# Attention phase, tensor engine: max-finding matmuls spread through each key block between the score and product matmuls

A Trainium2 kernel in raw Bass, reviewed for correctness before it was run.

## The reference

~~~python
import numpy as np
import jax
import jax.numpy as jnp
def _softmax(x, axis=-1):
    return jax.nn.softmax(x, axis=axis)
def _gelu(x):
    return jax.nn.gelu(x, approximate=True)
def _silu(x):
    return jax.nn.silu(x)
def _sigmoid(x):
    return jax.nn.sigmoid(x)
def _layernorm(x, axis=-1, eps=1e-05):
    m = jnp.mean(x, axis=axis, keepdims=True)
    v = jnp.var(x, axis=axis, keepdims=True)
    return (x - m) / jnp.sqrt(v + eps)
def _scatter_add(tgt, idx, src, axis=0):
    return tgt.at[idx].add(src)
def _segment_sum(src, seg, n):
    return jax.ops.segment_sum(src, seg, n)
kernel_name = 'mk_macaron_d1_jaxref_r4_9c28f5'
def setup_inputs(seed: int=0):
    np.random.seed(seed)
    _w = jnp.asarray
    def _L0_attn_setup():
        import jax, jax.numpy as jnp
        import numpy as np
        E = 256
        HID = 256
        H = 16
        D = HID // H
        ROPE_BASE = 10000.0
        def _rope(t):
            S = t.shape[2]
            inv_freq = 1.0 / ROPE_BASE ** (jnp.arange(0, D, 2, dtype=jnp.float32) / D)
            ang = jnp.arange(S, dtype=jnp.float32)[:, None] * inv_freq[None, :]
            cos, sin = (jnp.cos(ang), jnp.sin(ang))
            t1, t2 = (t[..., 0::2], t[..., 1::2])
            r1 = t1 * cos - t2 * sin
            r2 = t1 * sin + t2 * cos
            return jnp.stack([r1, r2], axis=-1).reshape(t.shape).astype(t.dtype)
        key = jax.random.key(seed)
        ks = jax.random.split(key, 7)
        sc_in = 1.0 / np.sqrt(E)
        sc_hid = 1.0 / np.sqrt(HID)
        return {'x': jax.random.normal(ks[0], (2, 512, E), dtype=jnp.float32), 'Wq': jax.random.normal(ks[1], (HID, E), dtype=jnp.float32) * sc_in, 'Wk': jax.random.normal(ks[2], (HID, E), dtype=jnp.float32) * sc_in, 'Wv': jax.random.normal(ks[3], (HID, E), dtype=jnp.float32) * sc_in, 'bv': jax.random.normal(ks[4], (HID,), dtype=jnp.float32) * sc_in, 'Wo': jax.random.normal(ks[5], (E, HID), dtype=jnp.float32) * sc_hid, 'bo': jax.random.normal(ks[6], (E,), dtype=jnp.float32) * sc_hid}
    _L0_attn_in = _L0_attn_setup()
    def _L0_ffn_setup():
        import jax, jax.numpy as jnp
        import numpy as np
        import math
        BETA = 0.9
        THRESHOLD = 1.0
        NUM_STEPS = 5
        ALPHA = 2.0
        @jax.custom_vjp
        def spike_fn(u):
            return (u > 0).astype(u.dtype)
        def _spike_fwd(u):
            return (spike_fn(u), u)
        def _spike_bwd(u, g):
            s = jnp.pi / 2.0 * ALPHA * u
            return (g * (ALPHA / 2.0) / (1.0 + s * s),)
        spike_fn.defvjp(_spike_fwd, _spike_bwd)
        key = jax.random.key(seed)
        k1, k2, k3 = jax.random.split(key, 3)
        n_embd = 256
        x = jax.random.normal(k1, (4, 512, n_embd), dtype=jnp.float32)
        W_fc = jax.random.normal(k2, (4 * n_embd, n_embd), dtype=jnp.float32) / math.sqrt(n_embd)
        W_proj = jax.random.normal(k3, (n_embd, 4 * n_embd), dtype=jnp.float32) / math.sqrt(4 * n_embd)
        return {'x': x, 'W_fc': W_fc, 'W_proj': W_proj}
    _L0_ffn_in = _L0_ffn_setup()
    _d = {'L0_attn_x': _L0_attn_in['x'], 'L0_attn_Wq': _L0_attn_in['Wq'], 'L0_attn_Wk': _L0_attn_in['Wk'], 'L0_attn_Wv': _L0_attn_in['Wv'], 'L0_attn_bv': _L0_attn_in['bv'], 'L0_attn_Wo': _L0_attn_in['Wo'], 'L0_attn_bo': _L0_attn_in['bo'], 'L0_ffn_W_fc': _L0_ffn_in['W_fc'], 'L0_ffn_W_proj': _L0_ffn_in['W_proj']}
    _x0 = _d['L0_attn_x']
    _d['L0_attn_x'] = jax.random.normal(jax.random.fold_in(jax.random.key(seed), 1), (2, 2048, 256), dtype=_x0.dtype)
    del _x0
    return _d
def reference(L0_attn_x, L0_attn_Wq, L0_attn_Wk, L0_attn_Wv, L0_attn_bv, L0_attn_Wo, L0_attn_bo, L0_ffn_W_fc, L0_ffn_W_proj):
    def _L0_attn_ref(x, Wq, Wk, Wv, bv, Wo, bo):
        import jax, jax.numpy as jnp
        import numpy as np
        E = 256
        HID = 256
        H = 16
        D = HID // H
        ROPE_BASE = 10000.0
        def _rope(t):
            S = t.shape[2]
            inv_freq = 1.0 / ROPE_BASE ** (jnp.arange(0, D, 2, dtype=jnp.float32) / D)
            ang = jnp.arange(S, dtype=jnp.float32)[:, None] * inv_freq[None, :]
            cos, sin = (jnp.cos(ang), jnp.sin(ang))
            t1, t2 = (t[..., 0::2], t[..., 1::2])
            r1 = t1 * cos - t2 * sin
            r2 = t1 * sin + t2 * cos
            return jnp.stack([r1, r2], axis=-1).reshape(t.shape).astype(t.dtype)
        B, S, _ = x.shape
        scale = 1.0 / np.sqrt(D)
        q = jnp.einsum('bse,he->bsh', x, Wq).reshape(B, S, H, D).transpose(0, 2, 1, 3)
        k = jnp.einsum('bse,he->bsh', x, Wk).reshape(B, S, H, D).transpose(0, 2, 1, 3)
        v = (jnp.einsum('bse,he->bsh', x, Wv) + bv).reshape(B, S, H, D).transpose(0, 2, 1, 3)
        q = _rope(q)
        k = _rope(k)
        scores = jnp.einsum('bhsd,bhtd->bhst', q, k) * scale
        causal = jnp.triu(jnp.ones((S, S), dtype=bool), k=1)
        scores = jnp.where(causal, -jnp.inf, scores)
        probs = jax.nn.softmax(scores, axis=-1)
        out = jnp.einsum('bhst,bhtd->bhsd', probs, v)
        out = out.transpose(0, 2, 1, 3).reshape(B, S, HID)
        return jnp.einsum('bsh,eh->bse', out, Wo) + bo
    def _L0_ffn_ref(x, W_fc, W_proj):
        import jax, jax.numpy as jnp
        import numpy as np
        import math
        BETA = 0.9
        THRESHOLD = 1.0
        NUM_STEPS = 5
        ALPHA = 2.0
        @jax.custom_vjp
        def spike_fn(u):
            return (u > 0).astype(u.dtype)
        def _spike_fwd(u):
            return (spike_fn(u), u)
        def _spike_bwd(u, g):
            s = jnp.pi / 2.0 * ALPHA * u
            return (g * (ALPHA / 2.0) / (1.0 + s * s),)
        spike_fn.defvjp(_spike_fwd, _spike_bwd)
        h = jnp.square(jax.nn.relu(jnp.einsum('bsd,fd->bsf', x, W_fc)))
        y = jnp.einsum('bsf,df->bsd', h, W_proj)
        def step(mem, _):
            reset = jax.lax.stop_gradient(spike_fn(mem - THRESHOLD))
            mem_new = BETA * mem + y - reset * THRESHOLD
            spk = spike_fn(mem_new - THRESHOLD)
            return (mem_new, spk)
        mem0 = jnp.zeros_like(y)
        _, spks = jax.lax.scan(step, mem0, None, length=NUM_STEPS)
        return jnp.sum(spks, axis=0) / NUM_STEPS
    x = L0_attn_x
    x = x + 0.5 * _L0_ffn_ref(_layernorm(x, axis=-1), L0_ffn_W_fc, L0_ffn_W_proj)
    x = x + _L0_attn_ref(_layernorm(x, axis=-1), L0_attn_Wq, L0_attn_Wk, L0_attn_Wv, L0_attn_bv, L0_attn_Wo, L0_attn_bo)
    x = x + 0.5 * _L0_ffn_ref(_layernorm(x, axis=-1), L0_ffn_W_fc, L0_ffn_W_proj)
    return x
_drawn_inputs = setup_inputs
def setup_inputs(seed=0):
    import zlib
    import numpy as np
    out = dict(_drawn_inputs(seed))
    spreads = {}
    factors = {}
    for name, (base, spread) in spreads.items():
        noise = np.random.default_rng([zlib.crc32(name.encode()), seed]).standard_normal(out[name].shape)
        drawn = base * np.exp(spread * noise) if base else spread * noise
        out[name] = jnp.asarray(drawn.astype(out[name].dtype))
    for name, factor in factors.items():
        out[name] = (out[name] * factor).astype(out[name].dtype)
    return out
~~~

## The kernel before

This version passed the check below.

Parts that the change does not touch are left out, as marked.

~~~python
import concourse.bass as bass
from concourse import mybir
from contextlib import ExitStack
F32 = mybir.dt.float32
F32R = mybir.dt.float32r
BF16 = mybir.dt.bfloat16
ALU = mybir.AluOpType
ACT = mybir.ActivationFunctionType
AX = mybir.AxisListType
P = 128
E = 256
EC = E // P
F = 1024
FC = F // P
B = 2
S = 2048
TOK = B * S
CH = 512
T = CH // P
NC = TOK // CH
H = 16
D = 16
G = 4
NG = H // G
EPS = 1e-5
BETA = 0.9
THRESHOLD = 1.0
STEPS = 5
HB = 3
LAG = 2
QS, KS = (0, 0, 1, 1, 0, 2), (0, 1, 0, 1, 2, 0)
NT = len(QS)
KR = NT * D
KC = KR + 3
NEG = -3.0e38
def ffn_phase(nc, first, src, dst, w, io):
    tag = "a" if first else "c"
    with ExitStack() as ctx:
        def sb(name, shape, dt=F32):
            return ctx.enter_context(nc.sbuf_tensor(f"{name}_{tag}", shape, dt))
        def pb(name, shape, dt=F32):
            return ctx.enter_context(nc.psum_tensor(f"{name}_{tag}", shape, dt))
        def sem(name):
            return ctx.enter_context(nc.semaphore(f"{name}_{tag}"))
        PN = 3 * E if first else E
# ... lines 46 to 62 left out
        if first:
# ... lines 64 to 71 left out
            staged = [rest[:, :, :].rearrange("p t n -> p (t n)"), qk[:, :, :].rearrange("p t n -> p (t n)"),
                      rq[:, 0:3, :].rearrange("p t n -> p (t n)")]
        else:
            ain = sb("ain", [P, T, E])
            xb = sb("xb", [P, T, E])
# ... lines 77 to 88 left out
        if first:
            names += ["mid_" + n for n in norm_steps]
            names += ["res_in", "qk_done", "qk_evac", "v_done", "v_evac", "v_out", "rope_mul", "rope_done",
                      "p0_done", "p1_done", "rest_done", "p2_done", "fill_done", "fill_evac", "qkT_out"]
        else:
            names += ["a_in", "a_T", "a_hi", "a_evac", "o_done", "xb_done", "x2_done", "kept", "res_done"]
        s = {n: sem(n) for n in names}
        passed = [sem("passed_pool"), sem("passed_dve")]
        CONSTS = 16 * (4 if first else 2)
        SP = 3 * (STEPS - 1) + 1
        def rows(ap, c):
            return ap[bass.ds(c * CH, CH), :].rearrange("(t p) e -> p t e", p=P)
        def pipeline(eng, body):
            lo, hi, end = (3, NC - 1, NC + 2) if first else (2, NC - 1, NC + 1)
            def at(it, n):
                body(it, n + 1 < NC, n < NC, 1 <= n <= NC, first and n >= 2)
# ... lines 105 to 112 left out
        def _(sp):
            sp.dma_start(ident[:, :], w["ident"]).then_inc(s["const_in"], 16)
            sp.dma_start(bias[:, :], w["bv" if first else "bo"].partition_broadcast(P)).then_inc(s["const_in"], 16)
            if first:
                for tab, name in ((cosb, "cos"), (sinb, "sin")):
# ... lines 118 to 120 left out
            if not first:
                sp.dma_start(ain[:, :, :], rows(io["attn"], 0)).then_inc(s["a_in"], 16)
            for st, name in zip(staged, ("up", "down", "qkv" if first else "o")):
                m = w[name]
                sp.dma_start(st.rearrange("p (c n) -> p c n", n=m.shape[1]), m.rearrange("(c p) n -> p c n", p=P))\
                  .then_inc(s["w_in"], 16)
            def body(it, pre, ffn, post, tail):
                if pre:
                    if first:
                        sp.wait_ge(s["pre_norm"], it + 1)
                    else:
                        sp.wait_ge(s["xb_done"], it + 1)
                        sp.wait_ge(s["a_T"], it + 1)
# ... lines 134 to 232 left out
        def _(dve):
# ... lines 234 to 263 left out
            def spikes(c, k0, k1):
                for k in range(k0, k1):
                    step, what = (k - 1) // 3, (k - 1) % 3
                    cur, sign, above = (y, 1.0, ALU.is_gt) if step == 0 else (mem[:, (step - 1) % 2], -1.0, ALU.is_lt)
                    cur = cur[:, :, :] if step == 0 else cur
                    if k == 0:
                        dve.wait_ge(s["y_evac"], c + 1)
# ... lines 271 to 278 left out
                    elif what == 1:
                        dve.scalar_tensor_tensor(out=mem[:, step % 2], in0=cur, scalar=sign * THRESHOLD,
                                                 in1=part[:, :, :], op0=above, op1=ALU.subtract)\
                           .then_inc(s["spike"], 1)
                    else:
                        dve.scalar_tensor_tensor(out=count[:, :, :], in0=mem[:, step % 2], scalar=-THRESHOLD,
                                                 in1=count[:, :, :], op0=ALU.is_lt, op1=ALU.add)\
                           .then_inc(s["spike"], 1)
            def sum_(c):
                dve.wait_ge(s["count_T"], c + 1)
                if first:
                    dve.wait_ge(s["res_in"], 16 * (c + 1))
                else:
                    dve.wait_ge(s["res_done"], c + 1)
                dve.wait_ge(s["sum_out"], 16 * c)
# ... lines 294 to 303 left out
            def body(it, pre, ffn, post, tail):
                j = it - 2
                for f in range(FC):
# ... lines 307 to 314 left out
                    if first:
# ... lines 316 to 334 left out
                        if post and f == 6:
                            low("mid", it - 1, mT_hi, mT_lo)
                    else:
                        if post and f < 5:
                            spikes(it - 1, 3 * f, min(3 * f + 3, SP))
# ... lines 340 to 361 left out
            if first:
                dve.wait_ge(s["x_in"], 16)
                norm_stats("pre", 0, xin, stats, mv, ln)
                norm("pre", 0, xin, xn, mv, ln)
            else:
                low("a", 0, mT_hi, mT_lo)
                attn_sum(0)
# ... lines 369 to 373 left out
        def _(pool):
# ... lines 375 to 423 left out
            if first:
                pool.wait_ge(s["w_lo"], 3)
            else:
                add_bias(0)
            pipeline(pool, body)
        @block.tensor
        def _(pe):
# ... lines 431 to 497 left out
            def body(it, pre, ffn, post, tail):
# ... lines 499 to 518 left out
                if pre:
                    pe.wait_ge(s["pre_norm"], it + 2)
                    if first:
                        pe.wait_ge(s["mid_evac"], it)
                    else:
                        pe.wait_ge(s["a_evac"], it + 2)
                    turn(xn, "pre_T")
# ... lines 526 to 533 left out
                if first and post:
# ... lines 535 to 545 left out
                    for t in range(T):
                        if t < 2:
                            if tail:
                                pe.wait_ge(s["fill_evac"], 6 * j + 5 + t)
                        else:
                            pe.wait_ge(s["qk_evac"], T * m + t - 1)
                        if t == 0:
# ... lines 553 to 566 left out
def attention_phase(nc, w, io):
    with ExitStack() as ctx:
        def sb(name, shape, dt=F32):
            return ctx.enter_context(nc.sbuf_tensor(name, shape, dt))
        def pb(name, shape, dt=F32):
            return ctx.enter_context(nc.psum_tensor(name, shape, dt))
        def sem(name):
            return ctx.enter_context(nc.semaphore(name))
        KB = S // P
        NJ = S // CH
        PAIRS = B * NG // 2
        PBUF = 4
        VW = 32
        qT = [sb(f"qT{p}", [P, NJ, G, CH], BF16) for p in range(2)]
        kT = [sb(f"kT{p}", [P, G, S], BF16) for p in range(2)]
        v_in = [sb(f"v_in{p}", [P, KB, G * D]) for p in range(2)]
        v_w = [sb(f"v_w{p}", [P, KB, G, VW]) for p in range(2)]
# ... lines 584 to 592 left out
        att = sb("att", [P, T, G * D])
        s_ps = [pb(f"s_ps{p}", [P, 2, CH]) for p in range(2)]
        m_ps = pb("m_ps", [P, 2, CH])
        o_ps = pb("o_ps", [P, CH])
# ... lines 597 to 599 left out
        vs_in = [sem(f"vs_in{p}") for p in range(2)]
        v_ready, s_done, exp_done, diag_done, pv_done = (sem(n) for n in (
            "v_ready", "s_done", "exp_done", "diag_done", "pv_done"))
        max_done, max_read, neg_done, neg_step, neg_turned, neg_out, shift_in = (sem(n) for n in (
            "max_done", "max_read", "neg_done", "neg_step", "neg_turned", "neg_out", "shift_in"))
# ... lines 605 to 608 left out
        def step_no(n, j):
            return NJ * n + j
        def exp_units(n, j, i):
            return 80 * n + 4 * j * (j + 1) + 2 * i
        def key_blocks(n, j, i):
            return 40 * n + 2 * j * (j + 1) + i
        SLOTS = NJ * (NJ + 1) * T // 2
        UNITS = [(j, t, h, k, CH if k < j else P * (t + 1))
                 for j in range(NJ) for t in range(T) for h in range(G) for k in range(j + 1)]
        MAX_FROM, MAX_TO = -18, 21
        def place_units():
            cost = [u[4] + 110 for u in UNITS]
            room = []
            for s in range(MAX_FROM, MAX_TO):
                j, b = [(j, b) for j in range(NJ) for b in range(T * j + T)][s % SLOTS]
                room.append(1 + T - max(0, b - T * j))
            slots, done, full, u = {}, 0, 0, 0
            for s, r in zip(range(MAX_FROM, MAX_TO), room):
                full += r * sum(cost) / sum(room)
                slots[s] = []
                while u < len(UNITS) and (done + cost[u] / 2 <= full):
                    slots[s].append(u)
                    done += cost[u]
                    u += 1
            assert u == len(UNITS)
            return slots
        unit_slots = place_units()
        found = [max(s for s in unit_slots for u in unit_slots[s] if UNITS[u][0] == m) for m in range(NJ)]
        TURN, OUT = 1, 2
        turn_slots = {f + TURN: m for m, f in enumerate(found)}
        out_slots = {f + OUT: m for m, f in enumerate(found)}
        SUM = 3
        sum_slots = [2 * j * (j + 1) + SUM for j in range(NJ)]
        def due(slots, s):
            return [(ahead, slots[x]) for ahead, x in ((0, s), (1, s - SLOTS)) if x in slots]
        def turns_before_sum(j):
            return sum(x <= sum_slots[j] for x in turn_slots) + sum(SLOTS + x <= sum_slots[j] for x in turn_slots)
        def sums_before_turn(m):
            x = found[m] + TURN
            return sum(y < x for y in sum_slots) - sum(y >= x + SLOTS for y in sum_slots) - 1
        LOADS = 16 * NT * (NJ + 1)
        FREE_P, FREE_S, FREE_M = PBUF, 2, 2
# ... lines 651 to 653 left out
        def preceding(dn, j):
            return (dn, j - 1) if j else (dn - 1, NJ - 1)
        def exists(i, dn):
            return not isinstance(i, int) or 2 * i + dn < B * NG
        def steps(eng, body):
# ... lines 659 to 669 left out
        block = ctx.enter_context(nc.Block())
        @block.sync
        def _(sp):
            sp.dma_start(ident[:, :], w["ident"]).then_inc(const_in, 16)
            sp.dma_start(mask[:, :], w["mask"]).then_inc(const_in, 16)
            def load(i, dn, terms):
                tok, row = place(i, dn)
                p = dn % 2
                for m in terms:
                    q, k = (io["qkT"][a, bass.ds(row + first, G * D), bass.ds(tok, S)] for a, first in
                            ((QS[m], 0), (KS[m], E)))
                    for j in range(NJ):
                        sp.dma_start(qT[p][D * m:D * (m + 1), j, :, :],
                                     q[:, j * CH:(j + 1) * CH].rearrange("(h d) t -> d h t", d=D))\
                          .then_inc(qk_in[p], 16)
                    sp.dma_start(kT[p][D * m:D * (m + 1), :, :], k.rearrange("(h d) t -> d h t", d=D))\
                      .then_inc(qk_in[p], 16)
                    if m == 0:
                        sp.dma_start(v_in[p][:, :, :], io["v"][bass.ds(tok, S), bass.ds(row, G * D)]
                                     .rearrange("(k p) n -> p k n", p=P)).then_inc(vs_in[p], 16)
            def shift(i, dn, j):
                n = 2 * i + dn
                sp.wait_ge(neg_out, step_no(n, j) + 1)
                for a in range(3):
                    sp.dma_start(qT[dn % 2][KR + a:KR + a + 1, j, :, :],
                                 shiftT[a * G * T:(a + 1) * G * T, :]).then_inc(shift_in, 16)
            def body(i, dn, j, final):
                n = 2 * i + dn
                if j < 3 and exists(i, dn + 1):
                    if j == 0 and (dn > 0):
                        sp.wait_ge(s_done, exp_units(n, 0, 0))
                        sp.wait_ge(v_ready, n)
                    load(i, dn + 1, (2 * j, 2 * j + 1))
                for b in range(T * j + T):
                    if b == SUM and (dn, j) != (0, 0):
                        store(i, *preceding(dn, j))
                    for ahead, m in due(out_slots, key_blocks(0, j, b)):
                        if exists(i, dn + ahead):
                            shift(i, dn + ahead, m)
                if final:
                    store(i, dn, j)
            def store(i, dn, j):
                tok, row = place(i, dn)
                sp.wait_ge(att_done, step_no(2 * i + dn, j) + 1)
                sp.dma_start(io["attn"][bass.ds(tok + j * CH, CH), bass.ds(row, G * D)]
                             .rearrange("(t p) n -> p t n", p=P), att[:, :, :]).then_inc(att_out, 16)
            load(0, 0, range(NT))
            for x in range(MAX_FROM, 0):
                if x in out_slots:
                    shift(0, 0, out_slots[x])
            steps(sp, body)
            sp.wait_ge(att_out, 16 * NJ * B * NG)
        @block.gpsimd
        def _(pool):
            for p in range(2):
                pool.memset(kT[p][KR:KC, :, :], 1.0).then_inc(ones_ok, 1)
                pool.wait_ge(ones_ok, 3 * p + 1)
                pool.memset(v_w[p][:, :, :, :], 0.0).then_inc(ones_ok, 1)
                pool.wait_ge(ones_ok, 3 * p + 2)
                pool.memset(v_w[p][:, :, :, D:D + 1], 1.0).then_inc(ones_ok, 1)
                pool.wait_ge(ones_ok, 3 * p + 3)
            def body(i, dn, j, final):
                n = 2 * i + dn
                for a in range(T):
                    pool.wait_ge(exp_done, FREE_S + exp_units(n, j, T * j + a + 1))
                    tile = probs[:, (T * j + a) % PBUF, :, P * a:P * (a + 1)]
                    pool.sem_inc(passed, 1)
                    pool.affine_select(out=tile, in_=tile, compare_op=ALU.is_ge, fill=0.0, base=0,
                                       pattern=[[0, G], [1, P]], channel_multiplier=-1).then_inc(diag_done, 1)
            steps(pool, body)
        @block.scalar
        def _(act):
            act.sem_inc(exp_done, FREE_S)
            act.wait_ge(const_in, 32)
            act.activation(identb[:, :], ident[:, :], ACT.Copy).then_inc(const_ok, 1)
            act.activation(maskb[:, :], mask[:, :], ACT.Copy).then_inc(const_ok, 1)
            def widen(i, dn):
                act.wait_ge(vs_in[dn % 2], 16 * (i + dn // 2 + 1))
                act.activation(v_w[dn % 2][:, :, :, 0:D].rearrange("p k h d -> p (k h) d"),
                               v_in[dn % 2][:, :, :].rearrange("p k (h d) -> p (k h) d", d=D), ACT.Copy)\
                    .then_inc(v_ready, 1)
            def read_sum(i, dn, j):
                n = 2 * i + dn
                act.wait_ge(pv_done, FREE_P + key_blocks(n, j, T * j + T))
                act.wait_ge(o_turned, step_no(n, j))
                act.activation(osum[:, :], o_ps[:, :], ACT.Copy).then_inc(o_read, 1)
            def body(i, dn, j, final):
                n = 2 * i + dn
                for b in range(T * j + T):
                    off = max(0, b - T * j) * P
                    act.wait_ge(pv_done, key_blocks(n, j, b) + 1)
                    for hp in range(2):
                        act.wait_ge(s_done, exp_units(n, j, b) + hp + 1)
                        act.activation(probs[:, b % PBUF, 2 * hp:2 * hp + 2, off:CH], s_ps[hp][:, :, off:CH], ACT.Exp)\
                           .then_inc(exp_done, 1)
                    if b == 1 and (dn, j) != (0, 0):
                        read_sum(i, *preceding(dn, j))
                if j == 1 and exists(i, dn + 1):
                    widen(i, dn + 1)
                if final:
                    read_sum(i, dn, j)
            act.wait_ge(ones_ok, 6)
            widen(0, 0)
            steps(act, body)
        @block.vector
        def _(dve):
            dve.sem_inc(max_read, FREE_M)
            dve.memset(negparts[:, :, :], 0.0).then_inc(neg_zero, 1)
            dve.wait_ge(neg_zero, 1)
            def unit(i, dn, u):
                n = 2 * i + dn
                j, t, h, k, width = UNITS[u]
                dve.wait_ge(max_done, len(UNITS) * n + u + 1)
                dve.tensor_reduce(maxes[:, h, t, k:k + 1], m_ps[:, u % 2, 0:width], AX.X, ALU.max)\
                   .then_inc(max_read, 1)
            def negate(i, dn, j):
                n = 2 * i + dn
                t = step_no(n, j)
                dve.wait_ge(max_read, FREE_M + len(UNITS) * n + 8 * (j + 1) * (j + 2))
                dve.tensor_reduce(negmax[:, :], maxes[:, :, :, 0:j + 1].rearrange("p h t k -> p (h t) k"), AX.X,
                                  ALU.max, negate=True).then_inc(neg_step, 1)
                dve.wait_ge(neg_step, 4 * t + 1)
                wait(dve, neg_turned, t)
                dve.tensor_copy(negparts[:, 0, :], negmax[:, :]).then_inc(neg_step, 1)
                dve.wait_ge(neg_step, 4 * t + 2)
                dve.tensor_tensor(negrest[:, :], negmax[:, :], negparts[:, 0, :], ALU.subtract).then_inc(neg_step, 1)
                dve.wait_ge(neg_step, 4 * t + 3)
                dve.tensor_copy(negparts[:, 1, :], negrest[:, :]).then_inc(neg_step, 1)
                dve.wait_ge(neg_step, 4 * t + 4)
                dve.tensor_tensor(negparts[:, 2, :], negrest[:, :], negparts[:, 1, :], ALU.subtract).then_inc(neg_done, 1)
            def send(i, dn, j):
                t = step_no(2 * i + dn, j)
                dve.wait_ge(neg_turned, t + 1)
                wait(dve, shift_in, 48 * t)
                dve.tensor_copy(shiftT[:, :], t_ps[:, 0:P // 2].bitcast(BF16)[0:3 * G * T, :]).then_inc(neg_out, 1)
            def normalise(i, dn, j):
                n = 2 * i + dn
                t = step_no(n, j)
                dve.wait_ge(o_turned, t + 1)
                sums = t_ps[:, :].rearrange("p (g w) -> p g w", w=VW)
                dve.reciprocal(denom[:, :].unsqueeze(2), sums[:, :, D:D + 1]).then_inc(denom_done, 1)
                dve.wait_ge(denom_done, t + 1)
                dve.wait_ge(att_out, 16 * t)
                dve.tensor_tensor(att[:, :, :].rearrange("p t (h d) -> p (t h) d", d=D), sums[:, :, 0:D],
                                  denom[:, :].unsqueeze(2).broadcast_to([P, T * G, D]), ALU.mult)\
                   .then_inc(att_done, 1)
            def slot(i, dn, x, ahead):
                for u in unit_slots.get(x, []):
                    unit(i, dn + ahead, u)
                    if u + 1 == len(UNITS) or UNITS[u + 1][0] > UNITS[u][0]:
                        negate(i, dn + ahead, UNITS[u][0])
                if x in out_slots:
                    send(i, dn + ahead, out_slots[x])
            def body(i, dn, j, final):
                for b in range(T * j + T):
                    x = key_blocks(0, j, b)
                    slot(i, dn, x, 0)
                    if exists(i, dn + 1):
                        slot(i, dn, x - SLOTS, 1)
                    if b == SUM and (dn, j) != (0, 0):
                        normalise(i, *preceding(dn, j))
                if final:
                    normalise(i, dn, j)
            for x in range(MAX_FROM, 0):
                slot(0, 0, x, 0)
            steps(dve, body)
        @block.tensor
        def _(pe):
            pe.sem_inc(pv_done, FREE_P)
            def find(i, dn, u):
                n = 2 * i + dn
                j, t, h, k, width = UNITS[u]
                if u == 0:
                    pe.wait_ge(qk_in[dn % 2], LOADS * (i + dn // 2 + 1))
                pe.wait_ge(max_read, len(UNITS) * n + u + 1)
                q = qT[dn % 2][0:KR, j, h, t * P:(t + 1) * P]
                mm = pe.matmul(m_ps[:, u % 2, 0:width], q, kT[dn % 2][0:KR, h, k * CH:k * CH + width],
                               start=True, stop=(k < j))
                if k == j:
                    mm = pe.matmul(m_ps[:, u % 2, width - P:width], identb[:, :], maskb[:, :], start=False, stop=True)
                mm.then_inc(max_done, 1)
            def turn_max(i, dn, j):
                n = 2 * i + dn
                wait(pe, att_done, NJ * n + sums_before_turn(j))
                wait(pe, neg_out, step_no(n, j))
                pe.wait_ge(neg_done, step_no(n, j) + 1)
                pe.transpose(t_ps[:, 0:P // 2].bitcast(BF16), negparts[:, :, :].rearrange("p a c -> p (a c)"),
                             identb[:, :]).then_inc(neg_turned, 1)
            def turn_sum(i, dn, j, final=False):
                n = 2 * i + dn
                wait(pe, att_done, step_no(n, j))
                turned = NJ * (n + (j + 1) // NJ) + turns_before_sum((j + 1) % NJ)
                if exists(i, dn + 1):
                    pe.wait_ge(neg_out, turned)
                else:
                    pe.wait_ge(neg_out, min(turned, NJ * B * NG))
                pe.wait_ge(o_read, step_no(n, j) + 1)
                for t in range(T):
                    mm = pe.transpose(t_ps[:, t * P:(t + 1) * P], osum[:, t * P:(t + 1) * P], ident[:, :])
                mm.then_inc(o_turned, 1)
            def scores(i, dn, j, b):
                n = 2 * i + dn
                off = max(0, b - T * j) * P
                if b == 0:
                    pe.wait_ge(shift_in, 48 * (step_no(n, j) + 1))
                for hp in range(2):
                    pe.wait_ge(exp_done, exp_units(n, j, b) + hp + 1)
                    for h in range(2):
                        mm = pe.matmul(s_ps[hp][:, h, off:CH], kT[dn % 2][0:KC, 2 * hp + h, b * P:(b + 1) * P],
                                       qT[dn % 2][0:KC, j, 2 * hp + h, off:CH], start=True, stop=True)
                    mm.then_inc(s_done, 1)
            def products(i, dn, j, b):
                n = 2 * i + dn
                off = max(0, b - T * j) * P
                if b == 0:
                    pe.wait_ge(o_read, step_no(n, j))
                    if j == 0:
                        pe.wait_ge(v_ready, n + 1)
                if b < T * j:
                    pe.wait_ge(exp_done, FREE_S + exp_units(n, j, b + 1))
                else:
                    pe.wait_ge(diag_done, T * step_no(n, j) + b - T * j + 1)
                for h in range(G):
                    mm = pe.matmul(o_ps[VW * h:VW * (h + 1), off:CH], v_w[dn % 2][:, b, h, :],
                                   probs[:, b % PBUF, h, off:CH], start=(b == 0), stop=(b == T * j + T - 1))
                mm.then_inc(pv_done, 1)
            def body(i, dn, j, final):
                last = T * j + T
                for b in range(last):
                    x = key_blocks(0, j, b)
                    scores(i, dn, j, b)
                    slot(i, dn, x, 0)
                    if exists(i, dn + 1):
                        slot(i, dn, x - SLOTS, 1)
                    if b >= 2:
                        products(i, dn, j, b - 2)
                    elif (dn, j) != (0, 0):
                        pdn, pj = preceding(dn, j)
                        products(i, pdn, pj, T * pj + T - 2 + b)
                    if b == SUM and (dn, j) != (0, 0):
                        turn_sum(i, *preceding(dn, j))
                if final:
                    for b in (last - 2, last - 1):
                        products(i, dn, j, b)
                    turn_sum(i, dn, j, True)
            def slot(i, dn, x, ahead):
                for u in unit_slots.get(x, []):
                    find(i, dn + ahead, u)
                if x in turn_slots:
                    turn_max(i, dn + ahead, turn_slots[x])
            pe.wait_ge(const_ok, 2)
            pe.wait_ge(ones_ok, 6)
            for x in range(MAX_FROM, 0):
                slot(0, 0, x, 0)
            steps(pe, body)
def build(nc, x, w, out):
    x1 = nc.dram_tensor("x1", (TOK, E), F32, kind="Internal").ap()
    v = nc.dram_tensor("v_tok", (TOK, E), F32, kind="Internal").ap()
    qkT = nc.dram_tensor("qkT_parts", (3, 2 * E, TOK), BF16, kind="Internal").ap()
    attn = nc.dram_tensor("attn_tok", (TOK, E), F32, kind="Internal").ap()
    ffn_phase(nc, True, x, x1, w, {"v": v, "qkT": qkT})
    attention_phase(nc, w, {"v": v, "qkT": qkT, "attn": attn})
    ffn_phase(nc, False, x1, out, w, {"attn": attn})
def kernel(L0_attn_x, L0_attn_Wq, L0_attn_Wk, L0_attn_Wv, L0_attn_bv, L0_attn_Wo, L0_attn_bo, L0_ffn_W_fc,
           L0_ffn_W_proj):
    import numpy as np
    import concourse.bacc as bacc
    from concourse.bass_utils import run_bass_kernel_spmd
    f32 = np.float32
    inv = (f32(1.0) / f32(10000.0) ** (np.arange(0, D, 2, dtype=f32) / f32(D))).astype(f32)
    angle = np.arange(S, dtype=f32)[:, None] * inv[None, :]
    scale = f32(D ** -0.5)
    def table(t):
        return np.tile(np.concatenate([t * scale, t], axis=1).astype(f32), (B, 1))
    arrays = {
        "x": np.asarray(L0_attn_x).reshape(TOK, E),
        "up": np.asarray(L0_ffn_W_fc).T,
        "down": np.asarray(L0_ffn_W_proj).T,
        "qkv": np.concatenate([np.asarray(L0_attn_Wq).T, np.asarray(L0_attn_Wk).T, np.asarray(L0_attn_Wv).T], axis=1),
        "o": np.asarray(L0_attn_Wo).T,
        "bv": np.asarray(L0_attn_bv),
        "bo": np.asarray(L0_attn_bo),
        "cos": table(np.cos(angle)),
        "sin": table(np.sin(angle)),
        "ident": np.eye(P, dtype=f32),
        "mask": np.triu(np.full((P, P), NEG, dtype=f32), k=1),
    }
    arrays = {k: np.ascontiguousarray(a) for k, a in arrays.items()}
    nc = bacc.Bacc("TRN2", target_bir_lowering=False, num_devices=1)
    w = {k: nc.dram_tensor(f"in_{k}", a.shape, F32, kind="ExternalInput").ap() for k, a in arrays.items()}
    out = nc.dram_tensor("out", (TOK, E), F32, kind="ExternalOutput").ap()
    build(nc, w["x"], w, out)
    r = run_bass_kernel_spmd(nc, [{f"in_{k}": a for k, a in arrays.items()}], core_ids=[0])
    return r.results[0]["out"].reshape(B, S, E)
~~~

## The change

The tensor engine used to issue both halves of a key block's scores, then every max-finding matmul of that slot in one burst, then the products. The change splits `scores` by head pair and cuts the slot's units into four parts. These are issued before the first score half, between the two halves, after the second half and after the products. The tensor engine can then do max-finding work while the scalar engine exponentiates, and it no longer waits in one place for the vector engine to drain the two `m_ps` banks.

~~~diff
--- before.py
+++ after.py
@@ -866,19 +866,18 @@
                 pe.wait_ge(o_read, step_no(n, j) + 1)
                 for t in range(T):
                     mm = pe.transpose(t_ps[:, t * P:(t + 1) * P], osum[:, t * P:(t + 1) * P], ident[:, :])
                 mm.then_inc(o_turned, 1)
-            def scores(i, dn, j, b):
+            def scores(i, dn, j, b, hp):
                 n = 2 * i + dn
                 off = max(0, b - T * j) * P
-                if b == 0:
+                if b == 0 and hp == 0:
                     pe.wait_ge(shift_in, 48 * (step_no(n, j) + 1))
-                for hp in range(2):
-                    pe.wait_ge(exp_done, exp_units(n, j, b) + hp + 1)
-                    for h in range(2):
-                        mm = pe.matmul(s_ps[hp][:, h, off:CH], kT[dn % 2][0:KC, 2 * hp + h, b * P:(b + 1) * P],
-                                       qT[dn % 2][0:KC, j, 2 * hp + h, off:CH], start=True, stop=True)
-                    mm.then_inc(s_done, 1)
+                pe.wait_ge(exp_done, exp_units(n, j, b) + hp + 1)
+                for h in range(2):
+                    mm = pe.matmul(s_ps[hp][:, h, off:CH], kT[dn % 2][0:KC, 2 * hp + h, b * P:(b + 1) * P],
+                                   qT[dn % 2][0:KC, j, 2 * hp + h, off:CH], start=True, stop=True)
+                mm.then_inc(s_done, 1)
             def products(i, dn, j, b):
                 n = 2 * i + dn
                 off = max(0, b - T * j) * P
                 if b == 0:
@@ -896,32 +895,40 @@
             def body(i, dn, j, final):
                 last = T * j + T
                 for b in range(last):
                     x = key_blocks(0, j, b)
-                    scores(i, dn, j, b)
-                    slot(i, dn, x, 0)
-                    if exists(i, dn + 1):
-                        slot(i, dn, x - SLOTS, 1)
+                    aheads = (0, 1) if exists(i, dn + 1) else (0,)
+                    units = [(ahead, u) for ahead in aheads for u in unit_slots.get(x - SLOTS * ahead, [])]
+                    turns = [(ahead, m) for ahead, m in due(turn_slots, x) if ahead in aheads]
+                    def some(quarter):
+                        for ahead, u in units[len(units) * quarter // 4:len(units) * (quarter + 1) // 4]:
+                            find(i, dn + ahead, u)
+                    some(0)
+                    scores(i, dn, j, b, 0)
+                    some(1)
+                    scores(i, dn, j, b, 1)
+                    some(2)
+                    for ahead, m in turns:
+                        turn_max(i, dn + ahead, m)
                     if b >= 2:
                         products(i, dn, j, b - 2)
                     elif (dn, j) != (0, 0):
                         pdn, pj = preceding(dn, j)
                         products(i, pdn, pj, T * pj + T - 2 + b)
+                    some(3)
                     if b == SUM and (dn, j) != (0, 0):
                         turn_sum(i, *preceding(dn, j))
                 if final:
                     for b in (last - 2, last - 1):
                         products(i, dn, j, b)
                     turn_sum(i, dn, j, True)
-            def slot(i, dn, x, ahead):
-                for u in unit_slots.get(x, []):
-                    find(i, dn + ahead, u)
-                if x in turn_slots:
-                    turn_max(i, dn + ahead, turn_slots[x])
             pe.wait_ge(const_ok, 2)
             pe.wait_ge(ones_ok, 6)
             for x in range(MAX_FROM, 0):
-                slot(0, 0, x, 0)
+                for u in unit_slots[x]:
+                    find(0, 0, u)
+                if x in turn_slots:
+                    turn_max(0, 0, turn_slots[x])
             steps(pe, body)
 def build(nc, x, w, out):
     x1 = nc.dram_tensor("x1", (TOK, E), F32, kind="Internal").ap()
     v = nc.dram_tensor("v_tok", (TOK, E), F32, kind="Internal").ap()
~~~

## The check

The check is the build for the chip, then a run in the instruction-level simulator with its race detector on. The run must end, and the outputs must be finite and agree with the reference within bounds. The ways it can end:

A. it passes
B. a data race: two accesses to the same memory (SBUF, PSUM or DRAM) that nothing orders, a PSUM bank conflict among them
C. a semaphore race: a wait that different increments can meet, or an increment or clear that is not ordered with a wait and can change what the wait sees
D. deadlock or hang: instructions wait on each other for ever, whether the build finds the cycle, the simulator stops, or the run times out
E. NaN or inf turns up in an output or on the way
F. wrong values: finite, but they differ from the reference by more than the check allows
G. a read of memory that was never written or still holds another tile's data, or an access out of bounds
H. the build refuses the kernel: no space, an operand or instruction that the hardware rules do not allow, or a check of the builder such as low-precision accumulation
I. the chip stops the program with an error

## The review, before the run

Only tensor engine program order changes. Every wait and increment keeps its expression, so the main danger is a cycle between in-order queues.

**Unit coverage and order.** `units[len(units) * quarter // 4:len(units) * (quarter + 1) // 4]` over quarters 0 to 3 covers the list once. Ahead 0 precedes ahead 1, as on the vector engine. With `SLOTS` = 40 and slots -18 to 20, ahead 0 uses blocks 0–20 and ahead 1 uses blocks 22–39, so one block never mixes them. `max_done` still counts units in the reader's order. `UNITS` has 160 entries, so the `u % 2` bank parity carries over between groups. `max_read` starts at 2, so unit u waits until unit u-2 has been read.

**Turns now precede the last quarter (least trusted place).** `turn_max` waits on `neg_done`, on `neg_out` for the previous turn, and on `att_done`. If any of these came from vector work placed after this block's last units, the tensor engine would wait before issuing `some(3)` and the two queues would lock.

- Unit costs total 87232 and room totals 172, about 507.2 per room.
- The last units fall at `found` = [-15, -8, 5, 20].
- Turns are at -14, -7, 6, 21, which are blocks 26, 33, 6, 21.
- Sends are at -13, -6, 7, 22, which are blocks 27, 34, 7, 22.
- Each `negate` lies one slot before its turn, and all of that slot's finds are already issued.
- A cycle needs `found[m] == found[m-1] + 1`, so that a send shares the next turn's block. The gaps are 7, 13 and 15, and 17 from m=3 to the next group's m=0, so this never happens.
- `att_done` targets at blocks 6, 21, 26, 33 are 4n, 4n+2, 4n+2, 4n+3. They are reached by block 3, 15, 15 and 27. All are earlier blocks.

**`turn_sum` at blocks 3, 7, 15, 27.** At block 7 it needs `neg_out` 4n+3. At block 27 it needs 4n+5 when a next group exists. Both sends happen in that same block, after the vector engine has read all the block's units. `some(3)` stands before `turn_sum`, so those units have been issued. The vector engine sends before it reaches `normalise`, which needs `o_turned`. No cycle.

**Finds ahead of scores.** `some(0)` can stall on `max_read`. The vector engine can then be held only by a send or `normalise` from an earlier block, whose tensor work is already issued. Unit 0's `qk_in` wait at block 22 depends on loads queued at the start of j=2, block 12. Scores at blocks 4, 12 and 24 need shifts whose slots are -6, 7 and 22, all earlier. For j=0 the shift slot is -13.

**Scores, exp and products.** `exp_done >= exp_units + hp + 1` with two initial credits still means the previous use of `s_ps[hp]` has been read. The `shift_in` wait on hp 0 covers hp 1 by program order. Products stay two blocks behind. The scalar engine needs the product from four blocks back, which has been issued.

**PSUM.** `s_ps` takes four banks, `m_ps` two, `o_ps` one and `t_ps` one, eight in all. A find and its mask matmul remain adjacent. Interleaving falls between groups in different banks, so the `start` clearing rule in the Trainium skill's PSUM page is not violated. `t_ps` writes keep their order, turn before sum.

**Buffer reuse.** Finds of group n-1 end at block 20. The loader's `s_done` wait covers that group's block 39. Finds read rows `0:KR`, which the shift rows do not touch.

**Prologue and names.** `unit_slots[x]` exists for every x from -18 to -1. The tensor engine's `slot` is gone along with its callers, and the vector engine has its own. The last group uses `aheads = (0,)`.

**Numerics.** The same matmuls run on the same operands, and the accumulation order in `o_ps` is unchanged.

What remains is the omitted `steps` and `wait` helpers, which the change does not touch.

A 92%, B 2%, C 1%, D 3%, E 0.3%, F 0.7%, G 0.3%, H 0.5%, I 0.2%

Forecast: A

## The result

The version passed the check.

## Which parts matter

Each of these was run through the same check:

- the change without its part at lines 909 to 909 (from `if b == SUM and (dn, j) != (0, 0):`) of the kernel before: deadlocked ("DeadlockException: Deadlock detected! / simulate(): machine quiescent with 24 timeline(s) still parked — deadlock: /   core 0 I-3214: parked on SemWait { wait: SyncWait { sync_type: semaphore, id: 184, ant_name: Some("att_done"), wait_mode: sem_ge_imm, wait_value: Some(1), wait_reg: None }, receive_overhead_ns: 0 }")

## Why

The change moves tensor engine instructions but keeps every wait and increment expression. Two things must therefore hold: each unit is still issued once and in order, and no engine waits for work behind its own blocked instruction.

**Units.** The slice `units[len(units) * quarter // 4:len(units) * (quarter + 1) // 4]` tiles the list over quarters 0 to 3. Thus `max_done` still counts units in the order in which the vector engine's `unit` reads them.

The run with a part left out bears on this. The only addition at that place, before `if b == SUM and (dn, j) != (0, 0):`, is `some(3)`. Without it the kernel deadlocked. A block with n ≥ 1 units then loses n − 3n//4 (floor division), which is at least one.

The deadlock can be counted out:
- Suppose d units are lost before unit u. The vector engine can read at most u − d units, because each needs its `max_done` count.
- `max_read` starts at `FREE_M` = 2, so it reaches at most 2 + u − d. `find` needs u + 1, so two losses stop the tensor engine.
- One room is worth about 507 cost units. Blocks 0 and 1 have rooms 5 and 4, so each holds at least one unit of at most 622. Two losses exist by block 2.
- Block 4 has room 5 and at least four units, three of them in the first three quarters. The tensor engine therefore parks in `find` no later than block 4.

In code order, that `find` stands before `turn_sum` for step 0, which is at block 7. The vector engine waits in `unit` for `max_done`, before its own block 7 `normalise`, the only code that raises `att_done`. The sync engine reaches `store` at j = 1, b = 3 and waits for `att_done` of 1. This matches the printed `wait_value: Some(1)`. The tool text names no engine, so assigning that wait to the store rests on this count.

**Turns before the last quarter.** `turn_max` now precedes `some(3)`. It is safe because `TURN, OUT = 1, 2` puts each `negate` one slot before its turn, and because the earlier sends, and the `normalise` calls that its `att_done` targets count, fall in earlier blocks. The finds end at slots −15, −8, 5 and 20, the turns come at −14, −7, 6 and 21, and the sends at −13, −6, 7 and 22. With `TURN` = 0, the negate for m = 3 would need the last unit, which is in `some(3)` of that block and would stand behind the waiting turn, and the engines could lock. The same would follow if two groups ended in adjacent slots. Not run.

**`turn_sum` after the last quarter.** At block 7 its `neg_out` target is 4n + 3, and that send is in the same block, after all the block's units on the vector engine. `some(3)` comes before `turn_sum`, so those units are already issued. With the two swapped, the tensor engine would wait for a send that stands behind an unissued unit. Not run.

**Score banks.** The wait `exp_units(n, j, b) + hp + 1` with two initial credits still means that the scalar engine has read `s_ps[hp]`. The `shift_in` wait under `b == 0 and hp == 0` covers the second half by program order. Moving it to `hp == 1` would let the first half read shift rows before they are ordered. Not run.

**PSUM groups.** A find and its mask matmul stay adjacent, and the groups that the change newly interleaves use different banks, so one group's `start` does not clear another's bits.

The one omission tests that the last quarter is present, not where it stands. No run shows the quarters in any other order, and `steps` and `wait` are not printed.

## On a chip

The pass shows order and values in the simulator; whether spreading the finds shortens the kernel on a chip is not shown by anything here. The Trainium skill's "PSUM — Partial Sum Buffer" says that two engines on one bank and quadrant at once raise a collision error. The semaphores order the accesses to each bank, but nothing shown proves that the simulator models that fault as the chip does.

## The review in hindsight

The forecast was right. The deciding step was the test of "Turns now precede the last quarter (least trusted place)". It computed the slots of finds, turns and sends, and stated when a cycle could form: "A cycle needs `found[m] == found[m-1] + 1`". One gap in it is miscounted: from m = 3 at slot 20 to the next group's m = 0 at block 25 the distance is 5, not 17, which is still more than one. The second was the remark that "`some(3)` stands before `turn_sum`, so those units have been issued." The check that the four quarters cover the list once is the one that the run with a part left out bears on.

The step "The vector engine can then be held only by a send or `normalise` from an earlier block" holds for `some(0)`, of which it speaks, but not for the later quarters. At block 22 the vector engine runs `send` for m = 3 and only then reads the next group's first units, in that same block. Slot −18 holds six units, so `some(0)` there issues unit 0 alone, which needs only the previous group's reads. Unit 2, in `some(1)`, waits until unit 0 has been read and can thus be held by a send of its own block. No cycle follows, because that send needs the transpose of block 21, already issued, and its `shift_in` wait concerns an earlier shift. The order of the two `slot` calls in the vector engine's `body` shows this case.

## What to carry to other kernels

When a burst of producer work is cut into parts and spread through a loop, show that the parts cover the list exactly once: here, leaving the last quarter unissued ended in a deadlock. The wait that the tool prints may be far from the cause; that run printed a wait on `att_done`, so follow the semaphore back through its producers to the first count that cannot be reached. Keep matmuls of one accumulation group from being split by another group's start in the same bank and quadrant, since the Trainium skill's "PSUM — Partial Sum Buffer" says such a start clears the bits without an error.
